# Scalar engine edge loop: first transposed one-hot of each group split from the further ones and issued ahead of the query copy

A Trainium2 kernel in raw Bass, reviewed for correctness before it was run.

## The reference

~~~python
import numpy as np
import jax
import jax.numpy as jnp
def _softmax(x, axis=-1):
    return jax.nn.softmax(x, axis=axis)
def _gelu(x):
    return jax.nn.gelu(x, approximate=True)
def _silu(x):
    return jax.nn.silu(x)
def _sigmoid(x):
    return jax.nn.sigmoid(x)
def _layernorm(x, axis=-1, eps=1e-05):
    m = jnp.mean(x, axis=axis, keepdims=True)
    v = jnp.var(x, axis=axis, keepdims=True)
    return (x - m) / jnp.sqrt(v + eps)
def _scatter_add(tgt, idx, src, axis=0):
    return tgt.at[idx].add(src)
def _segment_sum(src, seg, n):
    return jax.ops.segment_sum(src, seg, n)
kernel_name = 'mk_gnn_resnorm_d1_gnn_r32_6c48cc'
def setup_inputs(seed: int=0):
    np.random.seed(seed)
    _w = jnp.asarray
    def _rec_inputs():
        import jax
        import jax.numpy as jnp
        _gk = jax.random.key(seed)
        x = -0.000202 + 1 * jax.random.normal(jax.random.fold_in(_gk, 1), (3125, 128), jnp.float32)
        src = jax.random.randint(jax.random.fold_in(_gk, 2), (100000,), 0, 3125, jnp.int32)
        dst = jnp.minimum((3125 * jax.random.uniform(jax.random.fold_in(_gk, 3), (100000,)) ** 2.0).astype(jnp.int32), 99999)
        _o = jnp.argsort(dst, stable=True)
        src = src[_o]
        dst = dst[_o]
        return (x, src, dst)
    x, src, dst = _rec_inputs()
    def _L0_gnn_setup():
        import jax, jax.numpy as jnp
        import numpy as np
        N, E, D, H, L, FF = (50000, 15625, 128, 8, 2, 512)
        HD = D // H
        def _layernorm(x, g, b):
            mu = jnp.mean(x, axis=-1, keepdims=True)
            var = jnp.mean(jnp.square(x - mu), axis=-1, keepdims=True)
            return (x - mu) * jax.lax.rsqrt(var + 1e-05) * g + b
        def _forward(edge_index, x, Wq, bq, Wk, bk, Wv, bv, Wo, bo, Wpos, bpos, Wdeg, bdeg, ln1_g, ln1_b, ln2_g, ln2_b, W1, b1, W2, b2):
            n = x.shape[0]
            loops = jnp.arange(n, dtype=edge_index.dtype)
            src = jnp.concatenate([edge_index[0], loops])
            dst = jnp.concatenate([edge_index[1], loops])
            scale = np.float32(np.sqrt(HD))
            for l in range(L):
                xn = _layernorm(x, ln1_g[l], ln1_b[l])
                deg = jax.ops.segment_sum(jnp.ones_like(src, dtype=x.dtype), src, num_segments=n)
                deg = (deg - deg.mean()) / (jnp.std(deg, ddof=1) + 1e-06)
                pos = xn @ Wpos[l] + bpos[l] + deg[:, None] * Wdeg[l][0] + bdeg[l]
                xp = xn + pos
                q = (xp @ Wq[l] + bq[l]).reshape(n, H, HD)
                k = (xp @ Wk[l] + bk[l]).reshape(n, H, HD)
                v = (xp @ Wv[l] + bv[l]).reshape(n, H, HD)
                att = jnp.einsum('ehd,ehd->eh', q[dst], k[src]) / scale
                att = jnp.nan_to_num(jnp.clip(att, -50.0, 50.0), nan=0.0, posinf=50.0, neginf=-50.0)
                m = jax.ops.segment_max(att, dst, num_segments=n)
                ex = jnp.exp(att - m[dst])
                s = jax.ops.segment_sum(ex, dst, num_segments=n)
                alpha = ex / (s[dst] + 1e-16)
                msg = (v[src] * alpha[:, :, None]).reshape(-1, D)
                aggr = jax.ops.segment_sum(msg, dst, num_segments=n)
                x = x + (aggr @ Wo[l] + bo[l])
                h = jax.nn.gelu(_layernorm(x, ln2_g[l], ln2_b[l]) @ W1[l] + b1[l], approximate=False)
                x = x + (h @ W2[l] + b2[l])
            return x
        key = jax.random.key(seed)
        ks = jax.random.split(key, 16)
        inp = {'x': jax.random.normal(ks[0], (N, D), jnp.float32), 'edge_index': jax.random.randint(ks[1], (2, E), 0, N, jnp.int32)}
        def w(k, shape, fan_in):
            return jax.random.normal(k, shape, jnp.float32) / np.float32(np.sqrt(fan_in))
        inp['Wq'] = w(ks[2], (L, D, D), D)
        inp['Wk'] = w(ks[3], (L, D, D), D)
        inp['Wv'] = w(ks[4], (L, D, D), D)
        inp['Wo'] = w(ks[5], (L, D, D), D)
        inp['Wpos'] = w(ks[6], (L, D, D), D)
        inp['Wdeg'] = w(ks[7], (L, 1, D), 1)
        inp['W1'] = w(ks[8], (L, D, FF), D)
        inp['W2'] = w(ks[9], (L, FF, D), FF)
        for name, shape in [('bq', (L, D)), ('bk', (L, D)), ('bv', (L, D)), ('bo', (L, D)), ('bpos', (L, D)), ('bdeg', (L, D)), ('ln1_b', (L, D)), ('ln2_b', (L, D)), ('b1', (L, FF)), ('b2', (L, D))]:
            inp[name] = jnp.zeros(shape, jnp.float32)
        inp['ln1_g'] = jnp.ones((L, D), jnp.float32)
        inp['ln2_g'] = jnp.ones((L, D), jnp.float32)
        return inp
    _L0_gnn_all = _L0_gnn_setup()
    _L0_gnn_in = {k: v for k, v in _L0_gnn_all.items() if k in ('Wq', 'bq', 'Wk', 'bk', 'Wv', 'bv', 'Wo', 'bo', 'Wpos', 'bpos', 'Wdeg', 'bdeg', 'ln1_g', 'ln1_b', 'ln2_g', 'ln2_b', 'W1', 'b1', 'W2', 'b2')}
    del _L0_gnn_all
    return {'x': x, 'src': src, 'dst': dst, 'L0_gnn_Wq': _L0_gnn_in['Wq'], 'L0_gnn_bq': _L0_gnn_in['bq'], 'L0_gnn_Wk': _L0_gnn_in['Wk'], 'L0_gnn_bk': _L0_gnn_in['bk'], 'L0_gnn_Wv': _L0_gnn_in['Wv'], 'L0_gnn_bv': _L0_gnn_in['bv'], 'L0_gnn_Wo': _L0_gnn_in['Wo'], 'L0_gnn_bo': _L0_gnn_in['bo'], 'L0_gnn_Wpos': _L0_gnn_in['Wpos'], 'L0_gnn_bpos': _L0_gnn_in['bpos'], 'L0_gnn_Wdeg': _L0_gnn_in['Wdeg'], 'L0_gnn_bdeg': _L0_gnn_in['bdeg'], 'L0_gnn_ln1_g': _L0_gnn_in['ln1_g'], 'L0_gnn_ln1_b': _L0_gnn_in['ln1_b'], 'L0_gnn_ln2_g': _L0_gnn_in['ln2_g'], 'L0_gnn_ln2_b': _L0_gnn_in['ln2_b'], 'L0_gnn_W1': _L0_gnn_in['W1'], 'L0_gnn_b1': _L0_gnn_in['b1'], 'L0_gnn_W2': _L0_gnn_in['W2'], 'L0_gnn_b2': _L0_gnn_in['b2']}
def reference(x, src, dst, L0_gnn_Wq, L0_gnn_bq, L0_gnn_Wk, L0_gnn_bk, L0_gnn_Wv, L0_gnn_bv, L0_gnn_Wo, L0_gnn_bo, L0_gnn_Wpos, L0_gnn_bpos, L0_gnn_Wdeg, L0_gnn_bdeg, L0_gnn_ln1_g, L0_gnn_ln1_b, L0_gnn_ln2_g, L0_gnn_ln2_b, L0_gnn_W1, L0_gnn_b1, L0_gnn_W2, L0_gnn_b2):
    import jax
    import jax.numpy as jnp
    def _L0_gnn_ref(x, edge_index, Wq, bq, Wk, bk, Wv, bv, Wo, bo, Wpos, bpos, Wdeg, bdeg, ln1_g, ln1_b, ln2_g, ln2_b, W1, b1, W2, b2):
        import jax, jax.numpy as jnp
        import numpy as np
        N, E, D, H, L, FF = (50000, 15625, 128, 8, 2, 512)
        HD = D // H
        def _layernorm(x, g, b):
            mu = jnp.mean(x, axis=-1, keepdims=True)
            var = jnp.mean(jnp.square(x - mu), axis=-1, keepdims=True)
            return (x - mu) * jax.lax.rsqrt(var + 1e-05) * g + b
        def _forward(edge_index, x, Wq, bq, Wk, bk, Wv, bv, Wo, bo, Wpos, bpos, Wdeg, bdeg, ln1_g, ln1_b, ln2_g, ln2_b, W1, b1, W2, b2):
            n = x.shape[0]
            loops = jnp.arange(n, dtype=edge_index.dtype)
            src = jnp.concatenate([edge_index[0], loops])
            dst = jnp.concatenate([edge_index[1], loops])
            scale = np.float32(np.sqrt(HD))
            for l in range(L):
                xn = _layernorm(x, ln1_g[l], ln1_b[l])
                deg = jax.ops.segment_sum(jnp.ones_like(src, dtype=x.dtype), src, num_segments=n)
                deg = (deg - deg.mean()) / (jnp.std(deg, ddof=1) + 1e-06)
                pos = xn @ Wpos[l] + bpos[l] + deg[:, None] * Wdeg[l][0] + bdeg[l]
                xp = xn + pos
                q = (xp @ Wq[l] + bq[l]).reshape(n, H, HD)
                k = (xp @ Wk[l] + bk[l]).reshape(n, H, HD)
                v = (xp @ Wv[l] + bv[l]).reshape(n, H, HD)
                att = jnp.einsum('ehd,ehd->eh', q[dst], k[src]) / scale
                att = jnp.nan_to_num(jnp.clip(att, -50.0, 50.0), nan=0.0, posinf=50.0, neginf=-50.0)
                m = jax.ops.segment_max(att, dst, num_segments=n)
                ex = jnp.exp(att - m[dst])
                s = jax.ops.segment_sum(ex, dst, num_segments=n)
                alpha = ex / (s[dst] + 1e-16)
                msg = (v[src] * alpha[:, :, None]).reshape(-1, D)
                aggr = jax.ops.segment_sum(msg, dst, num_segments=n)
                x = x + (aggr @ Wo[l] + bo[l])
                h = jax.nn.gelu(_layernorm(x, ln2_g[l], ln2_b[l]) @ W1[l] + b1[l], approximate=False)
                x = x + (h @ W2[l] + b2[l])
            return x
        return _forward(edge_index, x, Wq, bq, Wk, bk, Wv, bv, Wo, bo, Wpos, bpos, Wdeg, bdeg, ln1_g, ln1_b, ln2_g, ln2_b, W1, b1, W2, b2)
    edge_index = jnp.stack([src, dst])
    x = _layernorm(x + _L0_gnn_ref(x, edge_index, L0_gnn_Wq, L0_gnn_bq, L0_gnn_Wk, L0_gnn_bk, L0_gnn_Wv, L0_gnn_bv, L0_gnn_Wo, L0_gnn_bo, L0_gnn_Wpos, L0_gnn_bpos, L0_gnn_Wdeg, L0_gnn_bdeg, L0_gnn_ln1_g, L0_gnn_ln1_b, L0_gnn_ln2_g, L0_gnn_ln2_b, L0_gnn_W1, L0_gnn_b1, L0_gnn_W2, L0_gnn_b2), axis=-1)
    return x
_drawn_inputs = setup_inputs
def setup_inputs(seed=0):
    import zlib
    import numpy as np
    out = dict(_drawn_inputs(seed))
    spreads = {'L0_gnn_bq': (0.0, 0.1),
     'L0_gnn_bk': (0.0, 0.1),
     'L0_gnn_bv': (0.0, 0.1),
     'L0_gnn_bo': (0.0, 0.1),
     'L0_gnn_bpos': (0.0, 0.1),
     'L0_gnn_bdeg': (0.0, 0.1),
     'L0_gnn_ln1_g': (1.0, 0.2),
     'L0_gnn_ln1_b': (0.0, 0.1),
     'L0_gnn_ln2_g': (1.0, 0.2),
     'L0_gnn_ln2_b': (0.0, 0.1),
     'L0_gnn_b1': (0.0, 0.1),
     'L0_gnn_b2': (0.0, 0.1)}
    factors = {}
    for name, (base, spread) in spreads.items():
        noise = np.random.default_rng([zlib.crc32(name.encode()), seed]).standard_normal(out[name].shape)
        drawn = base * np.exp(spread * noise) if base else spread * noise
        out[name] = jnp.asarray(drawn.astype(out[name].dtype))
    for name, factor in factors.items():
        out[name] = (out[name] * factor).astype(out[name].dtype)
    return out
~~~

## The kernel before

This version passed the check below.

Parts that the change does not touch are left out, as marked.

~~~python
import math
import numpy as np
import concourse.bass as bass
from concourse import mybir
from contextlib import ExitStack
F32 = mybir.dt.float32
BF16 = mybir.dt.bfloat16
I32 = mybir.dt.int32
ALU = mybir.AluOpType
ACT = mybir.ActivationFunctionType
AX = mybir.AxisListType
N, E, D, H, L, FF = 3125, 100000, 128, 8, 2, 512
HD = D // H
P = 128
NT = -(-N // P)
NLAST = N - (NT - 1) * P
GC = 8
GE = GC * P
WHOLE = E // GE
SECOND = GE // 2
FIRST = E - WHOLE * GE - SECOND
NG = WHOLE + 2
MW = D + H
SLOTS = 4
ROWS = 3
TURN = 2 * ROWS
UN = 5
TURN_OF_DVE = 4
NU = NT // UN
FC = FF // P
LO = 64
HI = -(-N // (2 * LO)) * 2
ER = E // P
EREST = E - P * ER
HB = 28
NHB = -(-E // (P * HB))
EC = NHB * HB
HOTS = 3
ROWS_AT = 3
FOLD_AT = 5
STATS_AT = 3
SCALES_AT = 5
QKV_AT = 9
ZT_BY = NHB - 3
EARLY_KV = 8
EARLY_AT = NHB - EARLY_KV
TAB_PIECES = (0, 6, 12, 18, 22, NT)
FIRST_SLOT, SLOT_END = 18, 42
NSLOT = SLOT_END - FIRST_SLOT
TAIL = 1
PAD = 16
EPS = 1e-5
CLIP = 50.0
SCALE = float(HD) ** 0.5
MEAN_DEG = (E + N) / N
TOFF = 32
FAR = 1 << 20
MAXPAIRS = NG * NT
WORD_BITS = 12
WORD = 1 << WORD_BITS
assert MAXPAIRS + TOFF < WORD and MAXPAIRS * WORD < 1 << 24
assert 2 * SLOT_END % TURN == 0 and 2 * SLOT_END + 10 < NG and 2 * FIRST_SLOT % TURN_OF_DVE == 0 and 2 * SLOT_END % TURN_OF_DVE == 0 and 2 * PAD >= NSLOT and NT % UN == 0 and 0 < FIRST <= SECOND and HB % 2 == 0 and ER < EC and NG % SLOTS == 3
def gnn_program(nc, x_d, src_d, dst_d, W, out_d):
    ctx = ExitStack()
    with ctx:
        def sb(name, shape, dt=F32):
            return ctx.enter_context(nc.sbuf_tensor(name, shape, dt))
        def sem(name):
            return ctx.enter_context(nc.semaphore(name))
# ... lines 70 to 81 left out
        kv = sb("kv", [P, SLOTS, GC, 2 * D])
        dst_rows = sb("dst_rows", [P, ROWS, GE], I32)
        dst_col = sb("dst_col", [P, GC, NG])
        src_idx = sb("src_idx", [P, GC, NG], I32)
        pair_tab = sb("pair_tab", [1, NG + 2], I32)
        dist = sb("dist", [P, GE], BF16)
        hotT = sb("hotT", [P, 2, GE], BF16)
        hot = sb("hot", [P, 2, GC, P])
        prod = sb("prod", [P, GE])
# ... lines 91 to 101 left out
        neg_base = sb("neg_base", [P, NT])
        neg_node = sb("neg_node", [P, NT])
        is_node = sb("is_node", [P, NT])
        eps_col = sb("eps_col", [P, 1])
# ... lines 106 to 156 left out
        qf = q_parts[:, :, :].rearrange("p t d -> p (t d)")
        def carve(at, *shape):
            names = " ".join(f"d{k}" for k in range(len(shape)))
            sizes = {f"d{k}": n for k, n in enumerate(shape)}
            return qf[:, at:at + math.prod(shape)].rearrange(f"p ({names}) -> p {names}", **sizes)
        hot_lo = [carve(i * LO * HB, HB, LO) for i in range(HOTS)]
        hot_hi = [carve(HOTS * LO * HB + i * HI * HB, HB, HI) for i in range(HOTS)]
# ... lines 164 to 166 left out
        src_lo = count_bufs[2].bitcast(BF16).rearrange("p (c two) -> p c two", two=2)
        src_hi = hotT[:, :, :].rearrange("p b e -> p (b e)")[:, 0:2 * EC].rearrange("p (c two) -> p c two", two=2)
        src_ci = prod[:, 0:EC].bitcast(I32)
        zT_all = acc[:, :, 0:D]
# ... lines 171 to 177 left out
        ps = ctx.enter_context(nc.psum_tensor("ps", [P, 8, 512], F32))
# ... lines 179 to 194 left out
        kv_tab = [nc.dram_tensor(f"kv_tab{l}", [NT * P, 2 * D], F32) for l in range(L)]
        out_tab = nc.dram_tensor("out_tab", [NT * P, D], F32)
# ... lines 197 to 211 left out
        hot_used = sem("hot_used")
        rows_in = [sems(f"rows_in{l}_", ROWS) for l in range(L)]
        dst_away = sem("dst_away")
        ext_ready = sem("ext_ready")
# ... lines 216 to 247 left out
        kv_in = [sems(f"kv_in{l}_", SLOTS) for l in range(L)]
        dist_done = sems("dist_done")
        hotT_ready = sems("hotT_ready")
        hotT_used = sems("hotT_used")
        prod_done = sems("prod_done")
        dot_done = sems("dot_done")
# ... lines 254 to 297 left out
        NCONST = 14
        RAW_LOADS = 16
        KEPT_LOADS = 4
        def pair_words(eng, base):
            read = {}
            def word(d):
                if d not in read:
                    w = eng.value_load(pair_tab[0:1, bass.ds(base + d + 2, 1)], min_val=0, max_val=MAXPAIRS * WORD + WORD - 1)
                    least = 0 if isinstance(base, int) and base + d < 0 else 1
                    read[d] = (eng.snap((w >> WORD_BITS).with_bounds(min_val=least, max_val=MAXPAIRS)),
                               eng.snap((w & (WORD - 1)).with_bounds(min_val=1, max_val=MAXPAIRS + TOFF)))
                return read[d]
            return word
        def tile_of(eng, pr, shift):
            return eng.snap((pr + TOFF - shift).with_bounds(min_val=0, max_val=NT - 1))
        def after(eng, semaphore, n):
            if not isinstance(n, int) or n > 0:
                eng.wait_ge(semaphore, n)
        def chunks_of(g):
            return -(-edges_of(g)[1] // P) if isinstance(g, int) else GC
        def edges_of(g):
            row = NG - 1 - g
            return ((0, FIRST), (FIRST, SECOND))[row] if row < 2 else (FIRST + SECOND + (row - 2) * GE, GE)
        def runs(slot, back):
            return slot is not None and (not isinstance(slot, int) or 0 <= slot - back < NSLOT)
        def slot_at(g):
            return g // 2 - FIRST_SLOT
        def slot_tile(eng, j):
            t = eng.value_load(slot_tab[0:1, bass.ds(j, 1)], min_val=0, max_val=NT - 1)
            return eng.snap(t.with_bounds(min_val=0, max_val=NT - 1))
        def tail_start(eng):
# ... lines 329 to 341 left out
        def tail_number(eng):
            return eng.snap(slots_less_tiles(eng) + (NT - TAIL))
        def at(t):
            return bass.ds(t, 1)
        def transposed_by(k):
            return 0 if k <= QKV_AT else min(NT, -(-NT * (k - QKV_AT) // (ZT_BY - QKV_AT)))
        @block.sync
        def _(sp):
# ... lines 350 to 383 left out
            for l in range(L):
                def store(t, s):
                    if l < L - 1:
                        to = kv_tab[l + 1][t * P:(t + 1) * P, :] if isinstance(t, int) else kv_tab[l + 1][bass.ds(t * P, P), :]
                        sp.dma_start(to, qkv[:, at(t), D:3 * D].rearrange("p o d -> p (o d)")).then_inc(row_out[l], 16)
                    else:
                        to = out_d[t * P:(t + 1) * P, :] if isinstance(t, int) else out_tab[bass.ds(t * P, P), :]
                        sp.dma_start(to, z2[s]).then_inc(row_out[l], 16)
                def stored(n):
                    if not isinstance(n, int) or n > 0:
                        wait_for_number(sp, row_out[l], 16 * n)
                def ready(n):
                    wait_for_number(sp, next_done if l < L - 1 else z2_done[l], n)
                for g in range(NG):
# ... lines 398 to 402 left out
                    first, n = edges_of(g)
                    sp.dma_start(dst_rows[:, r, 0:n], dst_d[first:first + n].partition_broadcast(P)).then_inc(rows_in[l][r], 16)
                    k, step = divmod(g - 9, 2)
                    if step == 0 and FIRST_SLOT <= k < SLOT_END:
# ... lines 407 to 410 left out
                start = tail_start(sp)
                with sp.If(start < NT - TAIL):
                    with sp.Fori(start, NT - TAIL) as done:
                        n = early_number(sp, done)
                        ready(n + 1)
# ... lines 416 to 427 left out
        def _(pool):
# ... lines 429 to 447 left out
            pool.affine_select(out=mirror[:, :], in_=mirror[:, :], compare_op=ALU.not_equal, fill=1.0, base=1 - NG,
                               pattern=[[1, NG]], channel_multiplier=1).then_inc(consts, 1)
            pool.iota(neg_node[:, :], pattern=[[-P, NT]], base=0, channel_multiplier=-1,
                      allow_small_or_imprecise_dtypes=True).then_inc(consts, 1)
            pool.iota(lane_row[:, :], pattern=[[1, P]], base=0, channel_multiplier=0,
# ... lines 453 to 455 left out
            for l in range(L):
# ... lines 457 to 462 left out
                for g in range(NG):
# ... lines 464 to 468 left out
                    for c in range(chunks_of(g)):
                        pool.indirect_dma_start(kv[:, u, c, :], None, kv_tab[l][:, :],
                                                bass.IndirectOffsetOnAxis(ap=src_idx[:, c, at(g)], axis=0)).then_inc(kv_in[l][u], 16)
        @block.scalar
        def _(act):
# ... lines 474 to 478 left out
            def stats_sd():
                act.wait_ge(mv_done, 3)
                nc.scalar.activation(sd[:, :], var[:, :], ACT.Sqrt, bias=eps_col[:, :]).then_inc(sd_done, 1)
            def normalise(t):
                after(act, tp_done, t - UN + 1)
                nc.scalar.activation(z[:, t % UN, :], x[:, t, :], ACT.Identity,
                                     bias=nmr[:, at(t)], scale=rstd[:, at(t)]).then_inc(z_done, 1)
            act.wait_ge(x_clear, 1)
            nc.scalar.dma_start(x[:, 0:NT - 1, :], x_d[0:(NT - 1) * P, :].rearrange("(t p) d -> p t d", p=P)).then_inc(x_in, 16)
# ... lines 488 to 491 left out
            nc.scalar.activation(dst_f, dst_i, ACT.Copy).then_inc(src_rows, 1)
            nc.scalar.activation(dst_back, dst_i, ACT.Abs, bias=last_col[0:NG, :]).then_inc(dst_away, 1)
            act.wait_ge(rows_T, 1)
            nc.scalar.activation(src_idx[:, :, :].rearrange("p (b c) g -> p b (c g)", b=2), ps[:, 0:2, 0:4 * NG], ACT.Relu).then_inc(cols_read, 1)
            act.wait_ge(rows_T, 2)
            nc.scalar.activation(dst_col[:, :, :].rearrange("p (b c) g -> p b (c g)", b=2), ps[:, 2:4, 0:4 * NG], ACT.Copy).then_inc(cols_read, 1)
            stats_sd()
            def fold_cols(l):
                act.wait_ge(f_ps, 3 * l + 1)
                nc.scalar.activation(posT, ps[:, 5, 0:P], ACT.Copy).then_inc(f_act, 1)
                link(nc.scalar.activation(cvec[:, 0:1], ps[:, 5, P:P + 1], ACT.Identity, bias=vecs[:, l, 4:5]))
                link(nc.scalar.activation(cvec[:, 1:2], cvec[:, 0:1], ACT.Identity, bias=vecs[:, l, 5:6]))
                nc.scalar.activation(c_bc, shared[:, :], ACT.Copy, scale=cvec[:, 1:2])
                nc.scalar.activation(wd_bc, ones[:, :], ACT.Copy, scale=vecs[:, l, 6:7]).then_inc(f_act, 1)
            def fold_scaled(l):
                act.wait_ge(f_ps, 3 * l + 2)
                nc.scalar.activation(w_scaled, ps[:, 6, 0:3 * D], ACT.Copy, scale=vecs[:, l, 0:1]).then_inc(f_act, 1)
            def fold_kept(l):
                act.wait_ge(f_ps, 3 * l + 3)
                nc.scalar.activation(wfold[:, l, :], ps[:, 7, 0:3 * D], ACT.Copy)
                nc.scalar.activation(degw[:, l, :], ps[:, 5, 0:3 * D], ACT.Copy)
                nc.scalar.activation(b1f[:, l, :], ps[:, 6, 0:FC], ACT.Copy)
                nc.scalar.activation(w1g[:, l, :], w1, ACT.Copy, scale=vecs[:, l, 2:3]).then_inc(f_done, 1)
            fold_cols(0)
            fold_scaled(0)
# ... lines 517 to 525 left out
            act.wait_ge(sq_sum, 1)
            nc.scalar.activation(dcol[:, 1:2], ps[:, 7, 0:1], ACT.Sqrt, scale=1.0 / (N - 1)).then_inc(deg_sd, 1)
            for l in range(L):
                def copy_agT(n, s, banks):
                    act.wait_ge(agT_ps[l], n + 1)
                    nc.scalar.activation(agT[s], banks["agT"], ACT.Copy).then_inc(agT_done[l], 1)
                def inverse_root(n, s, which, moments, log, scale):
                    act.wait_ge(moments, n + 1)
                    nc.scalar.activation(spot[:, s, which, 8:9], spot[:, s, which, 7:8], ACT.Ln, bias=eps_col[:, :]).then_inc(log, 1)
                    act.wait_ge(log, n + 1)
                    nc.scalar.activation(spot[:, s, which, 9:10], spot[:, s, which, 8:9], ACT.Exp, scale=-0.5).then_inc(scale, 1)
                def scale_x2(n, s):
                    inverse_root(n, s, 0, x2_moments[l], x2_log[l], x2_scale[l])
                def scale_x3(n, s):
                    inverse_root(n, s, 1, x3_moments[l], x3_log[l], x3_scale[l])
                def copy_z1T(n, s, banks):
                    act.wait_ge(z1T_ps[l], n + 1)
                    nc.scalar.activation(z1T[s], banks["z1T"], ACT.Copy).then_inc(z1T_done[l], 1)
                def gelu(n, s, banks):
                    act.wait_ge(h_ps[l], n + 1)
                    for c in range(FC):
                        last = nc.scalar.activation(hid[s][:, c * P:(c + 1) * P], banks["h"][c], ACT.Gelu, bias=b1f[:, l, c:c + 1])
                    last.then_inc(h_done[l], 1)
                def copy_z2T(n, s, banks):
                    if l < L - 1:
                        act.wait_ge(z2T_ps, n + 1)
                        nc.scalar.activation(z2T[s], banks["z2T"], ACT.Identity, bias=1.0).then_inc(z2T_done, 1)
                def gelu_only():
                    nc.scalar.preload_act_table_set("gelu_and_others")
                def log_and_exp():
                    nc.scalar.preload_act_table_set("natural_log_exp_and_others")
                log_and_exp()
                if l:
                    act.wait_ge(layer_done, l)
                for i in range(NU):
                    tb = slice(UN * i, UN * i + UN)
                    if l == 0:
                        act.wait_ge(qkv_done, UN * i + UN)
                    nc.scalar.activation(q_parts[:, tb, 0:D], qkv[:, tb, 0:D], ACT.Copy).then_inc(q_part[0], 1)
                for i in range(NU):
                    tb = slice(UN * i, UN * i + UN)
                    act.wait_ge(q_rest, l * NU + i + 1)
                    nc.scalar.activation(q_parts[:, tb, D:2 * D], acc[:, tb, 0:D], ACT.Copy).then_inc(q_part[1], 1)
                    if l == 0 and i < 2:
                        (fold_cols, fold_scaled)[i](1)
                act.sem_inc(hotT_used[l], 2)
                act.sem_inc(hotT_ready[l], 1)
                if l == 0:
                    act.wait_ge(tab_ready, 1)
                def one_hots(word, d, r, n):
                    a = word(d - 1)[0]
                    b, shift = word(d)
                    act.wait_ge(rows_in[l][r], 16 * (n + 1))
                    with act.Fori(a, b) as pr:
                        t = tile_of(act, pr, shift)
                        act.wait_ge(hotT_ready[l], pr + 1)
                        nc.scalar.activation(dist[:, :], dst_rows[:, r, :], ACT.Abs, bias=neg_node[:, at(t)]).then_inc(dist_done[l], 1)
                        act.wait_ge(dist_done[l], pr + 1)
                        act.wait_ge(hotT_used[l], pr + 1)
                        nc.scalar.activation(hotT[:, bass.ds(pr % 2, 1), :], dist[:, :], ACT.Relu, bias=1.0, scale=-1.0).then_inc(hotT_ready[l], 1)
                def copy_q(g, b):
                    act.wait_ge(hotT_used[l], b + 2)
                    full = chunks_of(g) * P
                    nc.scalar.activation(prod[:, 0:full], qd[:, 0:full], ACT.Copy).then_inc(q_copied[l], 1)
                def weights(u, g):
                    act.wait_ge(att_done[l], g + 1)
                    nch = chunks_of(g)
                    scores = att[:, 0:nch * H].rearrange("p (c h) -> p c h", h=H)
                    nc.scalar.activation(msg[:, u % 2, 0:nch, D:MW], scores, ACT.Exp, scale=1.0 / SCALE)
                    nc.scalar.activation(shares[:, 0:nch, :], scores, ACT.Exp, scale=1.0 / SCALE).then_inc(exp_done[l], 1)
                act.wait_ge(self_att, l + 1)
                nc.scalar.activation(acc[:, :, D:MW], self_scores.rearrange("p (t h) -> p t h", h=H), ACT.Exp,
                                     scale=1.0 / SCALE).then_inc(self_exp, 1)
                word = pair_words(act, 0)
                one_hots(word, 0, 0, 0)
                if l == 0:
                    fold_kept(1)
                copy_q(0, word(0)[0])
                one_hots(word, 1, 1, 0)
                def edge_group(word, d, g, u, r, n, slot=None):
                    even, odd = (slot is not None and u % 2 == k for k in (0, 1))
                    if even and runs(slot, 1):
                        copy_z1T(slot - 1, 0, in_slot)
                    if even and runs(slot, 2):
                        scale_x3(slot - 2, 0)
                    weights(u, g)
                    if odd and runs(slot, 0):
                        scale_x2(slot, 0)
                    if even and runs(slot, 1):
                        gelu_only()
                        gelu(slot - 1, 0, in_slot)
                    if even and runs(slot, 2):
                        copy_z2T(slot - 2, 0, in_slot)
                    if even and runs(slot, 0):
                        copy_agT(slot, 0, in_slot)
                    if even and runs(slot, 1):
                        log_and_exp()
                    if not isinstance(g, int) or g + 1 < NG:
                        copy_q(g + 1, word(d + 1)[0])
                    if not isinstance(g, int) or g + 2 < NG:
                        one_hots(word, d + 2, r, n)
                for g in range(TURN):
                    edge_group(word, g, g, g, (g + 2) % ROWS, (g + 2) // ROWS)
                with act.Fori(1, 2 * FIRST_SLOT // TURN) as i:
                    word = pair_words(act, TURN * i)
                    for u in range(TURN):
                        edge_group(word, u, TURN * i + u, u, (u + 2) % ROWS, TURN // ROWS * i + (u + 2) // ROWS)
                word = pair_words(act, 0)
                for g in range(2 * FIRST_SLOT, 2 * FIRST_SLOT + TURN):
                    edge_group(word, g, g, g, (g + 2) % ROWS, (g + 2) // ROWS, slot=slot_at(g))
                with act.Fori(2 * FIRST_SLOT // TURN + 1, 2 * SLOT_END // TURN) as i:
                    word = pair_words(act, TURN * i)
                    number = act.snap((TURN // 2 * i - FIRST_SLOT).with_bounds(min_val=TURN // 2, max_val=NSLOT - TURN // 2))
                    for u in range(TURN):
                        edge_group(word, u, TURN * i + u, u, (u + 2) % ROWS, TURN // ROWS * i + (u + 2) // ROWS, slot=number + u // 2)
                word = pair_words(act, 0)
                for g in range(2 * SLOT_END, NG):
                    edge_group(word, g, g, g, (g + 2) % ROWS, (g + 2) // ROWS, slot=slot_at(g))
                start = tail_start(act)
                with act.If(start < NT - TAIL):
                    with act.Fori(start, NT - TAIL) as done:
                        n = early_number(act, done)
                        copy_agT(n, 0, in_slot)
                        scale_x2(n, 0)
                        gelu_only()
                        copy_z1T(n, 0, in_slot)
                        gelu(n, 0, in_slot)
                        log_and_exp()
                        scale_x3(n, 0)
                        copy_z2T(n, 0, in_slot)
                n = tail_number(act)
                copy_agT(n, 0, in_tail)
                scale_x2(n, 0)
                gelu_only()
                for c in range(FC):
                    act.wait_ge(h_part[l], c + 1)
                    nc.scalar.activation(hid[0][:, c * P:(c + 1) * P], in_tail["h"][c], ACT.Gelu, bias=b1f[:, l, c:c + 1]).then_inc(hid_part[l], 1)
                log_and_exp()
                scale_x3(n, 0)
                copy_z2T(n, 0, in_tail)
        @block.vector
        def _(dve):
            links = [0]
            def link(ins):
                links[0] += 1
                ins.then_inc(chain, 1)
                dve.wait_ge(chain, links[0])
            def tile_stats(t):
                nc.vector.bn_stats(stats[:, at(t), :], x[:, at(t), :]).then_inc(st_done, 1)
            def variance():
                dve.wait_ge(st_done, NT)
# ... lines 677 to 798 left out
            for l in range(L):
                def blocks():
                    return dve.Fori(0, NU)
                def rest(tb):
                    return acc[:, tb, 0:D]
                with blocks() as i:
                    tb = bass.ds(UN * i, UN)
                    if l == 0:
                        dve.wait_ge(qkv_done, UN * i + UN)
# ... lines 808 to 812 left out
                    dve.wait_ge(self_prod, l * NU + i + 1)
                    nc.vector.tensor_reduce(self_dots[:, bass.ds(UN * H * i, UN * H)],
                                            prod[:, 0:UN * D].rearrange("p (n d) -> p n d", d=HD), AX.X, ALU.add).then_inc(self_dot, 1)
                dve.wait_ge(self_dot, l * NU + NU + 1)
# ... lines 817 to 819 left out
                nc.vector.tensor_tensor(self_scores, self_clip, self_ok, ALU.mult).then_inc(self_att, 1)
                with blocks() as i:
                    tb = bass.ds(UN * i, UN)
                    dve.wait_ge(q_part[1], l * NU + i + 1)
                    nc.vector.tensor_tensor(q_parts[:, tb, 2 * D:3 * D], rest(tb), q_parts[:, tb, D:2 * D], ALU.subtract).then_inc(q_part[2], 1)
                dve.wait_ge(q_part[2], l * NU + NU)
                dve.wait_ge(self_exp, l + 1)
                with blocks() as i:
                    tb = bass.ds(UN * i, UN)
                    nc.vector.tensor_tensor(acc[:, tb, 0:D].rearrange("p t (h d) -> p t h d", d=HD),
                                            qkv[:, tb, 2 * D:3 * D].rearrange("p t (h d) -> p t h d", d=HD),
# ... lines 831 to 834 left out
                dve.sem_inc(evac_done[l], 2)
                def evacuate(end, shift):
                    t = tile_of(dve, end - 1, shift)
                    dve.wait_ge(agg_done[l], end)
                    dve.wait_ge(evac_done[l], end + 1)
                    nc.vector.tensor_tensor(acc[:, at(t), :], acc[:, at(t), :],
                                            agg.unsqueeze(1), ALU.add).then_inc(evac_done[l], 1)
                def one_hot(u, g, t, done):
                    nch = chunks_of(g)
                    nc.vector.scalar_tensor_tensor(out=hot[:, u % 2, 0:nch, :], in0=dst_col[:, 0:nch, at(g)].broadcast_to([P, nch, P]),
                                                   scalar=neg_base[:, at(t)], in1=spread(lanes, 1, nch),
                                                   op0=ALU.add, op1=ALU.is_equal).then_inc(done[l], 1)
                def further_tiles(u, g, a, b, shift):
                    with dve.If(b > a + 1):
                        with dve.Fori(a + 1, b) as pr:
                            dve.wait_ge(agg_done[l], pr)
                            one_hot(u, g, tile_of(dve, pr, shift), hot_more)
                            evacuate(pr, shift)
                x_in_l = x if l == 0 else x1
                def share_out(t, n, s):
                    nc.vector.reciprocal(rsum[:, s, :], acc[:, at(t), D:MW].rearrange("p o h -> p (o h)")).then_inc(rs_done[l], 1)
                    dve.wait_ge(rs_done[l], n + 1)
                    nc.vector.tensor_tensor(ag[s].rearrange("p (h d) -> p h d", d=HD),
                                            acc[:, at(t), 0:D].rearrange("p o (h d) -> p (o h) d", d=HD),
                                            spread(rsum[:, s, :], 2, HD), ALU.mult).then_inc(ag_done[l], 1)
                def moments(n, s, which, source, summed, stats_done, moments_done):
# ... lines 861 to 866 left out
                def add_attention(t, n, s, banks, x2s):
                    dve.wait_ge(o_ps[l], n + 1)
                    nc.vector.tensor_tensor(x2s.unsqueeze(1), x_in_l[:, at(t), :], banks["o"].unsqueeze(1), ALU.add).then_inc(x2_sum[l], 1)
                    moments(n, s, 0, x2s, x2_sum[l], x2_stats[l], x2_moments[l])
                def normalise_x2(n, s, x2s):
# ... lines 872 to 874 left out
                def add_ffn(t, n, s, banks, x2s):
                    dve.wait_ge(y_ps[l], n + 1)
                    if l < L - 1:
                        nc.vector.tensor_tensor(x1[:, at(t), :], x2s.unsqueeze(1), banks["y"].unsqueeze(1), ALU.add).then_inc(x3_sum[l], 1)
                        moments(n, s, 1, x1[:, at(t), :].rearrange("p o d -> p (o d)"), x3_sum[l], x3_stats[l], x3_moments[l])
                    else:
                        nc.vector.tensor_tensor(x3[s], x2s, banks["y"], ALU.add).then_inc(x3_sum[l], 1)
                        dve.wait_ge(x3_sum[l], n + 1)
                        nc.vector.tensor_tensor(x3[s].unsqueeze(1), x3[s].unsqueeze(1), x[:, at(t), :], ALU.add).then_inc(x3_first, 1)
                        moments(n, s, 1, x3[s], x3_first, x3_stats[l], x3_moments[l])
                def normalise_x3(t, n, s, before=None):
                    dve.wait_ge(x3_scale[l], n + 1)
                    if l < L - 1:
                        source = x1[:, at(t), :]
                    else:
                        source = x3[s].unsqueeze(1)
                        before = n if before is None else before
                        if not isinstance(before, int) or before > 0:
                            dve.wait_ge(row_out[l], 16 * before)
                    nc.vector.tensor_scalar(z2[s].unsqueeze(1), source, spot[:, s, 1, 6:7], spot[:, s, 1, 9:10],
                                            ALU.subtract, ALU.mult).then_inc(z2_done[l], 1)
                def next_row(t, n, s, banks, before=None):
                    if l < L - 1:
                        dve.wait_ge(next_ps, n + 1)
                        before = n if before is None else before
                        if not isinstance(before, int) or before > 0:
                            dve.wait_ge(row_out[l], 16 * before)
                        nc.vector.scalar_tensor_tensor(out=qkv[:, at(t), :], in0=degw[:, l + 1, :].unsqueeze(1), scalar=degn[:, at(t)],
                                                       in1=banks["qkv"].unsqueeze(1), op0=ALU.mult, op1=ALU.add).then_inc(next_done, 1)
                def edge_group(u, i, g, word, d, ahead=True, slot=None):
                    half = msg[:, u % 2, :, :]
                    b, shift = word(d)
                    even, odd = (slot is not None and u % 2 == k for k in (0, 1))
                    nch = chunks_of(g)
                    full, scores = nch * P, nch * H
                    a, last_shift = word(d - 1)
                    one_hot(u, g, tile_of(dve, a, shift), hot_done)
                    dve.wait_ge(kv_in[l][u], 16 * (GC * i + nch))
                    if isinstance(g, int) and g == NG - 1:
                        dve.wait_ge(hotT_used[l], b + 2)
                    dve.wait_ge(q_copied[l], g + 1)
                    nc.vector.tensor_tensor(prod[:, 0:full].rearrange("p (c d) -> p c d", d=D), kv[:, u, 0:nch, 0:D],
# ... lines 917 to 935 left out
                    if odd and runs(slot, 2):
                        next_row(finished, slot - 2, 0, in_slot)
                    opened = isinstance(g, int) and g == 0
                    if not opened:
                        further_tiles(u + 1, g - 1, word(d - 2)[0], a, last_shift)
                    if even and runs(slot, 0):
# ... lines 942 to 949 left out
                    if even and runs(slot, 0):
                        dve.wait_ge(ag_done[l], slot + 1)
                    if not opened:
                        evacuate(a, last_shift)
                    if odd and runs(slot, 1):
# ... lines 955 to 958 left out
                for g in range(SLOTS):
                    edge_group(g, 0, g, word, g)
                with dve.Fori(1, 2 * FIRST_SLOT // SLOTS) as i:
                    word = pair_words(dve, SLOTS * i)
                    for u in range(SLOTS):
                        edge_group(u, i, SLOTS * i + u, word, u, ahead=u < SLOTS - 1)
                word = pair_words(dve, 0)
                for g in range(2 * FIRST_SLOT, 2 * FIRST_SLOT + TURN_OF_DVE):
                    edge_group(g % SLOTS, g // SLOTS, g, word, g, slot=slot_at(g))
                with dve.Fori(2 * FIRST_SLOT // TURN_OF_DVE + 1, 2 * SLOT_END // TURN_OF_DVE) as i:
                    word = pair_words(dve, TURN_OF_DVE * i)
                    number = dve.snap((TURN_OF_DVE // 2 * i - FIRST_SLOT).with_bounds(min_val=TURN_OF_DVE // 2, max_val=NSLOT - TURN_OF_DVE // 2))
# ... lines 971 to 973 left out
                for g in range(2 * SLOT_END, 2 * SLOT_END + SLOTS):
                    edge_group(g % SLOTS, g // SLOTS, g, word, g, slot=slot_at(g))
                with dve.Fori(2 * SLOT_END // SLOTS + 1, NG // SLOTS) as i:
                    word = pair_words(dve, SLOTS * i)
                    for u in range(SLOTS):
                        edge_group(u, i, SLOTS * i + u, word, u, ahead=u < SLOTS - 1)
                word = pair_words(dve, 0)
                for g in range(NG // SLOTS * SLOTS, NG):
                    edge_group(g % SLOTS, g // SLOTS, g, word, g, ahead=g < NG - 1)
                end, shift = word(NG - 1)
                further_tiles(NG - 1, NG - 1, word(NG - 2)[0], end, shift)
                start = tail_start(dve)
                n = tail_number(dve)
                evacuate(end, shift)
                settle(dve)
                dve.wait_ge(evac_done[l], end + 2)
                with dve.If(start < NT - TAIL):
                    with dve.Fori(start, NT - TAIL) as done:
                        m = early_number(dve, done)
                        t = early_tile(dve, done)
# ... lines 994 to 1019 left out
        def _(pe):
            MM = nc.tensor.matmul
# ... lines 1022 to 1096 left out
            for t in range(NT):
# ... lines 1098 to 1101 left out
                last = MM(q_first[t], zT_all[:, t, :], wfold[:, 0, 0:D], start=True, stop=True)
                if t % 4 == 3 or t == NT - 1:
                    last.then_inc(q_ps, 1)
            pe.wait_ge(qkv_done, NT)
            for part in (fold_transpose, fold_weights, fold_centre, fold_degree, fold_hidden):
                part(1)
            for l in range(L):
# ... lines 1109 to 1136 left out
                def project_next(n, s, banks):
                    if l < L - 1:
                        pe.wait_ge(z2T_done, n + 1)
                        MM(banks["qkv"], z2T[s], wfold[:, l + 1, :], start=True, stop=True).then_inc(next_ps, 1)
                def gather_q(u, g, a, b, shift):
                    if not (isinstance(g, int) and g == 0):
                        pe.wait_ge(q_copied[l], g)
                    def gather_pair(pr, first):
                        t = tile_of(pe, pr, shift)
                        pe.wait_ge(hotT_ready[l], pr + 2)
                        for c in range(chunks_of(g)):
                            for k in range(3):
                                last = MM(qd[:, c * P:(c + 1) * P], hotT[:, bass.ds(pr % 2, 1), c * P:(c + 1) * P],
                                          q_parts[:, at(t), k * D:(k + 1) * D], start=first and c % 4 == 0 and k == 0,
                                          stop=True, skip_group_check=True)
                        last.then_inc(hotT_used[l], 1)
                    gather_pair(a, True)
                    with pe.If(b > a + 1):
                        with pe.Fori(a + 1, b) as pr:
                            gather_pair(pr, False)
                def sum_pair(u, g, pr, first=False):
                    if first:
                        pe.wait_ge(hot_done[l], g + 1)
                    else:
                        pe.wait_ge(hot_more[l], pr + (1 if isinstance(g, int) and g == NG - 1 else 2))
                    pe.wait_ge(evac_done[l], pr + 2)
                    nch = chunks_of(g)
                    for c in range(nch):
# ... lines 1165 to 1168 left out
                def sum_further(u, g, a, b):
                    with pe.If(b > a + 1):
                        with pe.Fori(a + 1, b) as pr:
                            sum_pair(u, g, pr)
                def tail_biases():
                    pe.wait_ge(q_copied[l], NG)
                    MM(in_tail["o"], ones[0:1, :], bo_row[:, l, :], start=True, stop=False)
                    MM(in_tail["y"], ones[0:1, :], b2_row[:, l, :], start=True, stop=False)
                def pe_group(u, g, word, d, more=True, slot=None):
                    even, odd = (slot is not None and u % 2 == k for k in (0, 1))
                    if more:
                        gather_q(u + 1, g + 1, word(d)[0], *word(d + 1))
# ... lines 1181 to 1258 left out
_WEIGHTS = ["Wq", "bq", "Wk", "bk", "Wv", "bv", "Wo", "bo", "Wpos", "bpos", "Wdeg", "bdeg",
            "ln1_g", "ln1_b", "ln2_g", "ln2_b", "W1", "b1", "W2", "b2"]
def kernel(**inputs):
# ... lines 1262 to 1267 left out
    def given(name):
        a = _np.ascontiguousarray(inputs[name])
        arrays[f"in_{name}"] = a
        return nc.dram_tensor(f"in_{name}", a.shape, _mybir.dt.from_np(a.dtype), kind="ExternalInput").ap()
    x, src, dst = given("x"), given("src"), given("dst")
    weights = {k: given(f"L0_gnn_{k}") for k in _WEIGHTS}
    out = nc.dram_tensor("out_0", (N, D), _mybir.dt.float32, kind="ExternalOutput").ap()
# ... lines 1275 to 1278 left out
~~~

## The change

The Scalar engine builds the transposed one-hots that TensorE uses to gather query rows. Each group's first one-hot needs only its destination row and the free half of `hotT`, so it is moved ahead of `copy_q` for the group before it. It then runs while TensorE is still gathering that group, and TensorE finds its next one-hot ready once `copy_q` has released `qd`. The one-hots for any further tiles of the group stay behind the copy, in a loop that starts at the second pair.

~~~diff
--- before.py
+++ after.py
@@ -571,19 +571,23 @@
                 act.sem_inc(hotT_used[l], 2)
                 act.sem_inc(hotT_ready[l], 1)
                 if l == 0:
                     act.wait_ge(tab_ready, 1)
-                def one_hots(word, d, r, n):
+                def one_hot(pr, shift, r):
+                    t = tile_of(act, pr, shift)
+                    act.wait_ge(hotT_ready[l], pr + 1)
+                    nc.scalar.activation(dist[:, :], dst_rows[:, r, :], ACT.Abs, bias=neg_node[:, at(t)]).then_inc(dist_done[l], 1)
+                    act.wait_ge(dist_done[l], pr + 1)
+                    act.wait_ge(hotT_used[l], pr + 1)
+                    nc.scalar.activation(hotT[:, bass.ds(pr % 2, 1), :], dist[:, :], ACT.Relu, bias=1.0, scale=-1.0).then_inc(hotT_ready[l], 1)
+                def first_one_hot(word, d, r, n):
+                    act.wait_ge(rows_in[l][r], 16 * (n + 1))
+                    one_hot(word(d - 1)[0], word(d)[1], r)
+                def further_one_hots(word, d, r):
                     a = word(d - 1)[0]
                     b, shift = word(d)
-                    act.wait_ge(rows_in[l][r], 16 * (n + 1))
-                    with act.Fori(a, b) as pr:
-                        t = tile_of(act, pr, shift)
-                        act.wait_ge(hotT_ready[l], pr + 1)
-                        nc.scalar.activation(dist[:, :], dst_rows[:, r, :], ACT.Abs, bias=neg_node[:, at(t)]).then_inc(dist_done[l], 1)
-                        act.wait_ge(dist_done[l], pr + 1)
-                        act.wait_ge(hotT_used[l], pr + 1)
-                        nc.scalar.activation(hotT[:, bass.ds(pr % 2, 1), :], dist[:, :], ACT.Relu, bias=1.0, scale=-1.0).then_inc(hotT_ready[l], 1)
+                    with act.Fori(a + 1, b) as pr:
+                        one_hot(pr, shift, r)
                 def copy_q(g, b):
                     act.wait_ge(hotT_used[l], b + 2)
                     full = chunks_of(g) * P
                     nc.scalar.activation(prod[:, 0:full], qd[:, 0:full], ACT.Copy).then_inc(q_copied[l], 1)
@@ -596,13 +600,15 @@
                 act.wait_ge(self_att, l + 1)
                 nc.scalar.activation(acc[:, :, D:MW], self_scores.rearrange("p (t h) -> p t h", h=H), ACT.Exp,
                                      scale=1.0 / SCALE).then_inc(self_exp, 1)
                 word = pair_words(act, 0)
-                one_hots(word, 0, 0, 0)
+                first_one_hot(word, 0, 0, 0)
+                further_one_hots(word, 0, 0)
                 if l == 0:
                     fold_kept(1)
+                first_one_hot(word, 1, 1, 0)
                 copy_q(0, word(0)[0])
-                one_hots(word, 1, 1, 0)
+                further_one_hots(word, 1, 1)
                 def edge_group(word, d, g, u, r, n, slot=None):
                     even, odd = (slot is not None and u % 2 == k for k in (0, 1))
                     if even and runs(slot, 1):
                         copy_z1T(slot - 1, 0, in_slot)
@@ -619,12 +625,14 @@
                     if even and runs(slot, 0):
                         copy_agT(slot, 0, in_slot)
                     if even and runs(slot, 1):
                         log_and_exp()
+                    if not isinstance(g, int) or g + 2 < NG:
+                        first_one_hot(word, d + 2, r, n)
                     if not isinstance(g, int) or g + 1 < NG:
                         copy_q(g + 1, word(d + 1)[0])
                     if not isinstance(g, int) or g + 2 < NG:
-                        one_hots(word, d + 2, r, n)
+                        further_one_hots(word, d + 2, r)
                 for g in range(TURN):
                     edge_group(word, g, g, g, (g + 2) % ROWS, (g + 2) // ROWS)
                 with act.Fori(1, 2 * FIRST_SLOT // TURN) as i:
                     word = pair_words(act, TURN * i)
~~~

## The check

The check is the build for the chip, then a run in the instruction-level simulator with its race detector on. The run must end, and the outputs must be finite and agree with the reference within bounds. The ways it can end:

A. it passes
B. a data race: two accesses to the same memory (SBUF, PSUM or DRAM) that nothing orders, a PSUM bank conflict among them
C. a semaphore race: a wait that different increments can meet, or an increment or clear that is not ordered with a wait and can change what the wait sees
D. deadlock or hang: instructions wait on each other for ever, whether the build finds the cycle, the simulator stops, or the run times out
E. NaN or inf turns up in an output or on the way
F. wrong values: finite, but they differ from the reference by more than the check allows
G. a read of memory that was never written or still holds another tile's data, or an access out of bounds
H. the build refuses the kernel: no space, an operand or instruction that the hardware rules do not allow, or a check of the builder such as low-precision accumulation
I. the chip stops the program with an error

## The review, before the run

The old order in `edge_group(g)` was `copy_q(g+1)`, then all pairs of group g+2. The new order is the first pair of g+2, then `copy_q(g+1)`, then the rest. Write b for `word(d+1)[0]`. It is both the end of group g+1 and the first pair of g+2.

**`hotT` halves.** ScalarE writes them and TensorE reads them.
- `hotT_used` starts at 2 and gains 1 per gathered pair. `act.wait_ge(hotT_used[l], pr + 1)` with pr = b means pairs through b-2 are gathered, so the half being written is free.
- Pair b-1 may still be read, but it lies in the other half.
- For pair b, TensorE needs `hotT_ready >= b + 2`. The count starts at 1, so only that pair's own Relu reaches it.

**Deadlock through `hotT_used`.** The moved block waits for b+1, and the `copy_q(g+1)` behind it waits for b+2. The moved wait is weaker, so it adds no cycle. TensorE's gather of g+1 needs `q_copied >= g+1`, which comes from `copy_q(g)` one group earlier. All one-hots of g+1 were issued in `edge_group(g-1)`.

**`qd` and `prod`.** TensorE's gather of g+2 waits for `q_copied >= g+2`, which only `copy_q(g+1)` supplies. The early one-hot therefore cannot let TensorE overwrite `qd`. `copy_q` still follows `weights`, whose `att_done` wait covers the old `prod`.

**`dist`.** `hotT_ready >= pr + 1` orders the previous Relu before the next Abs. `dist_done >= pr + 1` orders Abs before Relu. Both counts are exact if every pair runs once.

**`dst_rows`.** The wait on `rows_in` still precedes the first pair and covers the later ones.
- The release wait on the sync queue is not shown. One based on `copy_q(g-3)` stays valid, because all one-hots of g-3 still precede that copy.
- A new cycle would need the load of row g+2 to wait for `copy_q(g+1)`. With three row buffers there is no reason for that.

**Prologue.** `first_one_hot(word, 1, 1, 0)` before `copy_q(0, ...)` obeys the same counts. `fold_kept(1)` keeps its place after group 0.

**Registers and indices.** `word(d)` is read first outside the pair loop, so the cached value is defined for both helpers. A table value used as `pr`, with `pr % 2` as a buffer index, is already what TensorE does in `gather_pair(a, True)`.

**Numerics.** The arithmetic is the same Abs and Relu on the same operands.

**Least trusted place:** `with act.Fori(a + 1, b) as pr:`. The old loop ran from a to b and never had zero trips. The new one is empty for every single-tile group, which is most of the 99.
- Comparable loops elsewhere are guarded: `with dve.If(b > a + 1):`, `with pe.If(b > a + 1):`, and `If(start < NT - TAIL)` at the tails. This one has no guard.
- If `Fori` tests at entry, the missing guard is harmless.
- If it tests only at the bottom, a group with a=2, b=3 runs a spurious pair 3. That raises `dist_done` to 4 and `hotT_ready` to 5.
- The true pair 3 then passes `dist_done >= 4` before its own Abs has finished, so Relu races Abs on `dist`. TensorE's wait for 5 is also met by the wrong Relu.
- A bottom test for inequality would instead run on until `hotT_used` blocks it for ever.

No shown line settles how `Fori` treats an empty range. Ordinary counted-loop meaning favours an entry test, and the existing guards argue the other way. Every other ordering closes.

Chances: A 0.51, B 0.22, C 0.05, D 0.12, E 0.01, F 0.04, G 0.01, H 0.03, I 0.01.

Forecast: A

## The result

The version failed with a data race.

~~~text
RaceCondition: Single-core race (core 0)
WRITE(dist) without proper synchronization with prior op READ(dist) which is Activation instruction #99, but this WRITE is only synchronized with Activation instructions through #98.
Prior Instruction I-7053 : ACT Activation out=[dt.bfloat16@hotT_set:R[Activation_tmp_7051][[2048, 128], [1, 1024]]] in=[dt.bfloat16@dist_set:[[1024, 128], [1, 1024]], 1, -1, 0] func=ActivationFunctionType.Relu  update:S[hotT_ready0]++1
Current Instruction I-7086 : ACT Activation out=[dt.bfloat16@dist_set:[[1024, 128], [1, 1024]]] in=[dt.int32@dst_rows_set+2048:[[3072, 128], [1, 1024]], dt.float32@neg_node_set:R[Activation_tmp_7084][[25, 128], [1, 1]], 1, 0] func=ActivationFunctionType.Abs  update:S[dist_done0]++1
~~~

## The repair

A later version passed the same check. Against the failing version:

~~~diff
--- before.py
+++ after.py
@@ -579,20 +579,21 @@
                     act.wait_ge(dist_done[l], pr + 1)
                     act.wait_ge(hotT_used[l], pr + 1)
                     nc.scalar.activation(hotT[:, bass.ds(pr % 2, 1), :], dist[:, :], ACT.Relu, bias=1.0, scale=-1.0).then_inc(hotT_ready[l], 1)
                 def first_one_hot(word, d, r, n):
                     act.wait_ge(rows_in[l][r], 16 * (n + 1))
                     one_hot(word(d - 1)[0], word(d)[1], r)
                 def further_one_hots(word, d, r):
                     a = word(d - 1)[0]
                     b, shift = word(d)
-                    with act.Fori(a + 1, b) as pr:
-                        one_hot(pr, shift, r)
+                    with act.If(b > a + 1):
+                        with act.Fori(a + 1, b) as pr:
+                            one_hot(pr, shift, r)
                 def copy_q(g, b):
                     act.wait_ge(hotT_used[l], b + 2)
                     full = chunks_of(g) * P
                     nc.scalar.activation(prod[:, 0:full], qd[:, 0:full], ACT.Copy).then_inc(q_copied[l], 1)
                 def weights(u, g):
                     act.wait_ge(att_done[l], g + 1)
                     nch = chunks_of(g)
                     scores = att[:, 0:nch * H].rearrange("p (c h) -> p c h", h=H)
                     nc.scalar.activation(msg[:, u % 2, 0:nch, D:MW], scores, ACT.Exp, scale=1.0 / SCALE)
~~~

## Why

**The lines.** The old `with act.Fori(a, b) as pr:` always had at least one trip, because every group has at least one pair. The change peels off the first pair and leaves `with act.Fori(a + 1, b) as pr:` with no guard. For a group with one pair, b equals a + 1 and the range is empty. The evidence says the body runs once all the same.

**Which group.** Groups are taken from the high end of the sorted edges. From `3125 * uniform ** 2`, about 852 edges fall in the last tile (nodes 3072 to 3124) and about 2,090 in the tile below it. These are expected counts, not a run.
- Group 0 (1,024 edges) spans two tiles: pairs 0 and 1. Its further loop has one proper trip.
- Group 1 lies inside one tile: pair 2, so a = 2 and b = 3. Its further loop is `Fori(3, 3)`.

**The counts in layer 0.** `hotT_ready` starts at 1 from `act.sem_inc(hotT_ready[l], 1)`.
1. Pairs 0, 1 and 2 raise it to 4, and `dist_done` to 3.
2. The surplus trip runs with pr = 3. It waits for `hotT_ready` 4 and issues an Abs. It then waits for `dist_done` 4, which its own Abs supplies. `hotT_used` 4 is already met, since `copy_q(0, ...)` waited for 2 + 2. Its Relu then reads `dist`, and will raise `hotT_ready` to 5.
3. `edge_group(0)` issues `weights`, then `first_one_hot(word, 2, 2, 0)`, whose pr is also 3. Its `act.wait_ge(hotT_ready[l], pr + 1)` asks for 4, which held before the surplus Relu. Its Abs therefore writes `dist` with nothing ordering it after that Relu.

**The match with the message.** Within a trip, the `dist_done` wait covers the Abs, and the Relu is the next Activation. That fits "through #98" against #99. The current Abs reads `dst_rows_set+2048`. The partition step is 3072 = 3 × 1024, so this is row buffer 2, the one group 2 uses. The surplus trip would read row buffer 1, so the loop had already ended. An endless loop on an inequality test is thereby ruled out.

**The repair.** `with act.If(b > a + 1):` around the loop is the whole change. It matters only where the range is empty, and the version with it passes. That is the strongest evidence that the empty range ran a trip. It is a cure: the surplus Abs, Relu and increments are gone, so each wait again counts one increment per pair. No wait was added to please the checker.

**Not involved.** Moving `first_one_hot` ahead of `copy_q`, the moved `rows_in` wait and the prologue order are all kept in the passing version.

**Not settled.** The code of `Fori` is not printed, so the test at the bottom of the loop is inferred. The identification of group 1 rests on expected edge counts together with the row buffer in the message.

## On a chip

It could well do harm (not run), if the chip executes the same loop. The `dist` overlap itself is between instructions of one in-order engine and might pass unnoticed, but the surplus Relu also leaves `hotT_ready` one ahead. For pair 3 TensorE also waits for `q_copied` 2, from `copy_q(1, ...)`, which follows the true Relu of pair 3 on the same engine, so that pair is probably gathered rightly. By the expected counts group 2 has a further pair, 4, and its wait for 6 is already met by pair 3's Relu. TensorE can then gather pair 4 from the half of `hotT` that still holds pair 2's one-hot, built from group 1's row, and finite wrong sums follow. This rests on the code's counts; no chip run is shown.

## The review in hindsight

The review named the cause and chose another letter. It picked out `with act.Fori(a + 1, b) as pr:` and worked a=2, b=3 with the right totals, 4 for `dist_done` and 5 for `hotT_ready`. It then gave A 0.51 and B 0.22.

The step that went wrong is "Ordinary counted-loop meaning favours an entry test, and the existing guards argue the other way." It set a general habit against evidence from this very file. `with dve.If(b > a + 1):` and `with pe.If(b > a + 1):` wrap `Fori(a + 1, b)` over the same kind of range, and the tails guard `Fori(start, NT - TAIL)` as well. An `If` that repeats the loop's own condition has little purpose unless an empty range is unsafe. The old `Fori(a, b)`, never empty, was the one printed loop with bounds read at run time that had no guard. Together these pointed to B.

It also placed the race one step late. It had the true Relu racing the true Abs through `dist_done`. The first unordered pair is the true Abs against the surplus Relu, because `act.wait_ge(hotT_ready[l], pr + 1)` asks only for 4. That is the pair the tool reported.

## What to carry to other kernels

When the first trip is peeled off a loop, ask whether the remaining range can be empty, and whether the loop construct skips its body then. Sibling loops over the same bounds that sit under an `If` are evidence that it does not. One surplus trip adds one more increment to every semaphore that the body increments, so later waits on those semaphores written as "pair number + 1" can pass one increment too early.
